# A change to a kernel

A Trainium2 kernel in Tile for eight cores. Each change is traced through the code before it is run; then its result is given, and at the end why.

## The inputs

From the reference program:

~~~python
kernel_name = 'mk_seq_postln_d1_jaxref_r4_aea2b0'
~~~

The reference program's inputs, by name, type and shape, before any split over the cores:

~~~text
L0_attn_x: bfloat16 [8, 512, 256]
L0_attn_w_down_q: bfloat16 [128, 256]
L0_attn_w_down_kv: bfloat16 [128, 256]
L0_attn_w_up_q: bfloat16 [1024, 128]
L0_attn_w_up_k: bfloat16 [1024, 128]
L0_attn_w_up_v: bfloat16 [1024, 128]
L0_attn_w_out: bfloat16 [256, 1024]
L0_attn_ln_scale: bfloat16 [256]
L0_attn_ln_bias: bfloat16 [256]
L0_ffn_w1_w: bfloat16 [1024, 256]
L0_ffn_w1_s: bfloat16 [1024]
L0_ffn_w2_w: bfloat16 [1024, 256]
L0_ffn_w2_s: bfloat16 [1024]
L0_ffn_h1_w: bfloat16 [1024, 1024]
L0_ffn_h1_s: bfloat16 [1024]
L0_ffn_h2_w: bfloat16 [1024, 1024]
L0_ffn_h2_s: bfloat16 [1024]
L0_ffn_w3_w: bfloat16 [256, 1024]
L0_ffn_w3_s: bfloat16 [256]
~~~

## The kernel

This version passes the check below.

~~~python
import numpy as np
import ml_dtypes
from contextlib import ExitStack
from concourse import mybir
BF = mybir.dt.bfloat16
FP16 = mybir.dt.float16
F32 = mybir.dt.float32
AF = mybir.ActivationFunctionType
OP = mybir.AluOpType
AX = mybir.AxisListType
CORES = ("core_a", "core_b", "hbm")
def input_shard_spec():
    return {
        "L0_attn_x": (CORES, None, None),
        "L0_attn_w_out": (None, CORES),
        "L0_ffn_w1_w": (CORES, None),
        "L0_ffn_w2_w": (CORES, None),
        "L0_ffn_h1_w": (CORES, None),
        "L0_ffn_h2_w": (CORES, None),
        "L0_ffn_w3_w": (None, CORES),
    }
def _tables():
    bf = ml_dtypes.bfloat16
    ident = np.eye(128, dtype=np.float32)
    sel = np.zeros((128, 128), np.float32)
    sel[0, :] = 1.0
    sel[64, :] = 1.0
    inv = 1.0 / 10000.0 ** (np.arange(0, 64, 2, dtype=np.float32) / 64)
    ang = np.outer(np.arange(512, dtype=np.float32), inv)
    full_c = np.concatenate([np.cos(ang), np.cos(ang)], -1)[:, ::2]
    full_s = np.concatenate([np.sin(ang), np.sin(ang)], -1)[:, ::2]
    freq = (np.arange(128) % 64) // 2
    cos = full_c.T[freq]
    sin = full_s.T[freq] * np.where(np.arange(128) % 2 == 0, -1.0, 1.0)[:, None]
    a = np.concatenate([ident, 2.0 * ident, sel], 1).astype(bf)
    b = np.concatenate([cos, sin, ident], 1).astype(np.float16)
    return a, b
def kernel(tc, ins, outs):
    nc = tc.nc
    out = outs[0]
    x = ins["L0_attn_x"]
    EPS = 1e-5
    tabA, tabB = _tables()
    tA = nc.inline_tensor(tabA, name="tabA")
    tB = nc.inline_tensor(tabB, name="tabB")
    ET = mybir.EngineType
    with ExitStack() as es:
        cst = es.enter_context(tc.sbuf_pool(name="cst", bufs=1))
        wk = es.enter_context(tc.sbuf_pool(name="wk", bufs=2))
        psx = es.enter_context(tc.psum_pool(name="psx", bufs=1))
        psum_stack = ExitStack()
        pse = psum_stack.enter_context(tc.psum_pool(name="pse", bufs=3))
        psv = psum_stack.enter_context(tc.psum_pool(name="psv", bufs=1))
        def etile(dt=F32):
            return pse.tile([128, 2, 512 if dt == F32 else 1024], dt, tag="e", name="e")
        def vtile(n=512, dt=F32):
            return psv.tile([128, n], dt, tag="v", name="v")
        def xtile(n=512, dt=F32):
            return psx.tile([128, n], dt, tag="x", name="x")
        consts = cst.tile([128, 384], BF, name="consts")
        ident, ident2, sel = [consts[:, i * 128:(i + 1) * 128] for i in range(3)]
        x_sb = cst.tile([128, 4, 256], BF, name="x_sb")
        tab = cst.tile([128, 1152], FP16, name="tab")
        cosT, sinT, ident16 = tab[:, 0:512], tab[:, 512:1024], tab[:, 1024:1152]
        wd = cst.tile([128, 2, 256], BF, name="wd")
        rowsL = cst.tile([4, 128], BF, name="rowsL")
        rows = cst.tile([34, 128], BF, name="rows")
        wup = {nm: cst.tile([128, 8, 128], BF, name="wup_" + nm) for nm in "qkv"}
        nat12 = cst.tile([128, 2, 256], BF, name="nat12")
        nato = cst.tile([128, 2, 128], BF, name="nato")
        nath1 = cst.tile([128, 1024], BF, name="nath1")
        nath2 = cst.tile([128, 1024], BF, name="nath2")
        nat3 = cst.tile([128, 2, 128], BF, name="nat3")
        def row(ap):
            return ap.rearrange("(a b) -> a b", b=128)
        def up(nm):
            return ins["L0_attn_w_up_" + nm][:, :].rearrange("(p c) f -> p c f", p=128)
        es.enter_context(tc.manual_schedule())
        x_r = x[0].rearrange("(c p) f -> p c f", p=128)
        nc.sync.dma_start(out=x_sb[:, 0:2], in_=x_r[:, 0:2])
        nc.sync.dma_start(out=x_sb[:, 2:4], in_=x_r[:, 2:4])
        nc.scalar.dma_start(out=wd[:, 0, :], in_=ins["L0_attn_w_down_q"][:, :])
        nc.sync.dma_start(out=consts[:], in_=tA[:, :])
        nc.scalar.dma_start(out=wd[:, 1, :], in_=ins["L0_attn_w_down_kv"][:, :])
        nc.sync.dma_start(out=rowsL[0:2, :], in_=row(ins["L0_attn_ln_scale"][:]))
        nc.scalar.dma_start(out=tab[:, 1024:1152], in_=tB[:, 1024:1152])
        nc.sync.dma_start(out=rowsL[2:4, :], in_=row(ins["L0_attn_ln_bias"][:]))
        nc.sync.dma_start(out=wup["q"][:], in_=up("q"))
        nc.sync.dma_start(out=wup["k"][:], in_=up("k"))
        nc.sync.dma_start(out=tab[:, 0:1024], in_=tB[:, 0:1024])
        nc.sync.dma_start(out=wup["v"][:], in_=up("v"))
        nc.sync.dma_start(out=nat12[:, 0, :], in_=ins["L0_ffn_w1_w"][:, :])
        nc.sync.dma_start(out=nat12[:, 1, :], in_=ins["L0_ffn_w2_w"][:, :])
        nc.sync.dma_start(out=nato[:], in_=ins["L0_attn_w_out"][:, :].rearrange("(c p) f -> p c f", p=128))
        for i, nm in enumerate(["w1_s", "w2_s", "h1_s", "h2_s"]):
            nc.sync.dma_start(out=rows[8 * i:8 * i + 8, :], in_=row(ins["L0_ffn_" + nm][:]))
        nc.sync.dma_start(out=rows[32:34, :], in_=row(ins["L0_ffn_w3_s"][:]))
        nc.sync.dma_start(out=nath1[:], in_=ins["L0_ffn_h1_w"][:, :])
        nc.sync.dma_start(out=nath2[:], in_=ins["L0_ffn_h2_w"][:, :])
        nc.sync.dma_start(out=nat3[:], in_=ins["L0_ffn_w3_w"][:, :].rearrange("(c p) f -> p c f", p=128))
        wgO = cst.tile([128, 8, 256], BF, name="wgO")
        wgA = cst.tile([128, 8, 512], BF, name="wgA")
        wgB = cst.tile([128, 8, 1024], BF, name="wgB")
        wgC = cst.tile([128, 8, 1280], BF, name="wgC")
        every = [cst.tile([128, 8, n * 256], BF, name=f"every{i}") for i, n in enumerate((2, 1, 1))]
        myO = cst.tile([128, 256], BF, name="myO")
        myA = cst.tile([128, 512], BF, name="myA")
        myB = cst.tile([128, 1024], BF, name="myB")
        myC = cst.tile([128, 1280], BF, name="myC")
        cc = es.enter_context(tc.collective(
            replica_groups=[list(range(8))],
            shared_outs=[wgO[:], wgA[:], wgB[:], wgC[:]] + [e[:] for e in every], sems=7))
        def gather(dst, src, sem):
            inc = cc.remote_dma_broadcast_einops(dst, src, remote_sem=sem, repeat="R p f -> S p R f")
            cc.wait_inc(sem, inc, acquire=[dst])
        warm = cst.tile([128, 512], BF, name="warm")
        nc.vector.memset(warm[:], 0.0)
        mhalf = cst.tile([128, 4], F32, name="mhalf")
        nc.gpsimd.memset(mhalf[:], -0.5)
        one4 = cst.tile([128, 4], F32, name="one4")
        nc.gpsimd.memset(one4[:], 1.0)
        nc.gpsimd.tensor_tensor(one4[:], one4[:], mhalf[:], op=OP.pow)
        mts = [cst.tile([128, 512], BF, name=f"mt{i}") for i in range(2)]
        for m in mts:
            nc.gpsimd.memset(m[:], 0.0)
        v_sb = cst.tile([128, 4, 16, 65], BF, name="v_sb")
        nc.gpsimd.memset(v_sb[:, :, :, 64:65], 1.0)
        def rstd_of(mv, n, tag):
            t = wk.tile([128, n], F32, tag="ve" + tag, name="ve")
            nc.gpsimd.tensor_scalar(t[:], mv, EPS, None, op0=OP.add)
            r = wk.tile([128, n], F32, tag="rs" + tag, name="rs")
            nc.gpsimd.tensor_tensor(r[:], t[:], mhalf[:, 0:n], op=OP.pow)
            return r
        st = cst.tile([128, 4, 6], F32, name="st")
        mv = cst.tile([128, 4, 2], F32, name="mv")
        rs = []
        for hf in range(2):
            for c in (2 * hf, 2 * hf + 1):
                nc.vector.bn_stats(st[:, c, :], x_sb[:, c, :])
            for c in (2 * hf, 2 * hf + 1):
                nc.vector.bn_aggr(mv[:, c, :], st[:, c, :])
            rs.append(rstd_of(mv[:, 2 * hf:2 * hf + 2, 1], 2, f"a{hf}"))
        wps = etile()
        def warm_pe(n):
            for _ in range(n):
                nc.tensor.matmul(wps[:, 0, :], warm[:, 0:128], warm[:], start=True, stop=True)
        warm_pe(8)
        wdT = cst.tile([128, 2, 2, 128], BF, name="wdT")
        scl = cst.tile([128, 4], F32, name="scl")
        pt = vtile(1024, BF)
        for a in range(2):
            for b in range(2):
                o = (a * 2 + b) * 128
                nc.tensor.transpose(pt[:, o:o + 128], wd[:, a, b * 128:(b + 1) * 128], ident)
        nc.tensor.transpose(pt[:, 512:516], rowsL[:], ident[0:4, 0:4])
        nc.scalar.copy(wdT[:].rearrange("p a b f -> p (a b f)"), pt[:, 0:512])
        nc.scalar.copy(scl[:], pt[:, 512:516])
        warm_pe(3)
        xh = cst.tile([128, 4, 256], FP16, name="xh")
        for c in range(4):
            nc.vector.tensor_scalar(xh[:, c, :], x_sb[:, c, :], mv[:, c, 0:1], rs[c // 2][:, c % 2:c % 2 + 1],
                                    op0=OP.subtract, op1=OP.mult)
        wT = {nm: cst.tile([128, 1024], BF, name="wT_" + nm) for nm in ("q", "k")}
        wTs = cst.tile([128, 2, 256], BF, name="wTs")
        pws = {}
        def up_T(nm):
            pws[nm] = etile(BF)[:, 0, :]
            for b in range(8):
                nc.tensor.transpose(pws[nm][:, b * 128:(b + 1) * 128], wup[nm][:, b, :], ident)
        def up_ev(nm, eng, j0, j1):
            src = pws[nm].rearrange("p (c j) -> p c j", c=8)[:, :, j0:j1]
            dst = wT[nm][:].rearrange("p (j c) -> p c j", c=8)[:, :, j0:j1]
            eng(dst, src)
        def up_swap(nm, eng):
            for e in range(2):
                src = pws[nm].rearrange("p (c e j) -> p e c j", c=4, e=2)[:, e, :, 0:32]
                dst = wTs[:, 0 if nm == "q" else 1, :].rearrange("p (j c e) -> p e c j", c=4, e=2)[:, 1 - e]
                eng(dst, src)
        ph = [xtile(512, FP16), etile(FP16)[:, 0, 0:512]]
        for c in range(4):
            for d in range(2):
                nc.tensor.transpose(ph[d][:, c * 128:(c + 1) * 128], xh[:, c, d * 128:(d + 1) * 128], ident16)
        up_T("q")
        up_T("k")
        hT = cst.tile([128, 2, 512], FP16, name="hT")
        nc.scalar.activation(hT[:, 0, :], ph[0], AF.Identity, scale=scl[:, 0:1], bias=scl[:, 2:3])
        nc.vector.tensor_scalar(hT[:, 1, :], ph[1], scl[:, 1:2], scl[:, 3:4], op0=OP.mult, op1=OP.add)
        cT = [cst.tile([128, 512], FP16, name=f"cT{a}") for a in range(2)]
        pc = [xtile(), vtile()]
        for a in range(2):
            for d in range(2):
                nc.tensor.matmul(pc[a][:], wdT[:, a, d, :], hT[:, d, :], start=d == 0, stop=d == 1)
        up_ev("q", nc.scalar.copy, 0, 128)
        up_ev("k", nc.vector.tensor_copy, 0, 32)
        nc.vector.tensor_copy(cT[0][:], pc[0][:])
        up_swap("q", nc.scalar.copy)
        nc.scalar.copy(cT[1][:], pc[1][:])
        up_swap("k", nc.vector.tensor_copy)
        up_ev("k", nc.scalar.copy, 32, 128)
        qkr = [cst.tile([128, 2, 512], FP16, name=f"r{p}") for p in range(8)]
        cb = cosT.unsqueeze(1).broadcast_to([128, 2, 512])
        sb = sinT.unsqueeze(1).broadcast_to([128, 2, 512])
        AB = {}
        def proj(p, i, ps, swapped=False):
            nm = ("q", "k")[i]
            w = wTs[:, i, p * 128:(p + 1) * 128] if swapped else wT[nm][:, p * 128:(p + 1) * 128]
            nc.tensor.matmul(ps, w, cT[i][:], start=True, stop=True)
        def ab_tiles(p):
            AB[p] = [wk.tile([128, 2, 512], FP16, tag=t, name=t) for t in ("A", "B", "t1", "t2")]
        def stage_P(p, i, ps):
            if i == 0:
                ab_tiles(p)
            A, B = AB[p][0:2]
            proj(p, i, ps)
            nc.scalar.copy(A[:, i, :], ps)
            if i == 1:
                for e in range(2):
                    nc.sync.dma_start(out=B[e:128:2], in_=A[1 - e:128:2])
        def rope_t1(p):
            (nc.vector if p in (1, 2, 3, 5) else nc.gpsimd).tensor_tensor(AB[p][2][:], AB[p][0][:], cb, op=OP.mult)
        def rope_r(p):
            A, B, t1, t2 = AB[p]
            nc.gpsimd.tensor_tensor(t2[:], B[:], sb, op=OP.mult)
            nc.gpsimd.tensor_tensor(qkr[p][:], t1[:], t2[:], op=OP.add)
        ab_tiles(0)
        A, B, t1, t2 = AB[0]
        pAq, pBq, pAk, pBk = vtile(), etile(), etile(), xtile()
        proj(0, 0, pAq[:])
        proj(0, 0, pBq[:, 0, :], True)
        proj(0, 1, pAk[:, 0, :])
        proj(0, 1, pBk[:], True)
        nc.scalar.copy(A[:, 1, :], pAk[:, 0, :])
        nc.scalar.copy(B[:, 1, :], pBk[:])
        nc.vector.tensor_tensor(t1[:, 0, :], pAq[:], cosT, op=OP.mult)
        nc.vector.tensor_tensor(t2[:, 0, :], pBq[:, 0, :], sinT, op=OP.mult)
        nc.vector.tensor_tensor(qkr[0][:, 0, :], t1[:, 0, :], t2[:, 0, :], op=OP.add)
        nc.vector.tensor_tensor(t1[:, 1, :], A[:, 1, :], cosT, op=OP.mult)
        nc.vector.tensor_tensor(t2[:, 1, :], B[:, 1, :], sinT, op=OP.mult)
        nc.vector.tensor_tensor(qkr[0][:, 1, :], t1[:, 1, :], t2[:, 1, :], op=OP.add)
        ab_tiles(1)
        pA, pB = etile(), etile()
        for i in range(2):
            proj(1, i, pA[:, i, :])
        for i in range(2):
            proj(1, i, pB[:, i, :], True)
        nc.scalar.copy(AB[1][0][:].rearrange("p a b -> p (a b)"), pA[:].rearrange("p a b -> p (a b)"))
        nc.scalar.copy(AB[1][1][:].rearrange("p a b -> p (a b)"), pB[:].rearrange("p a b -> p (a b)"))
        mxs = {}
        def stage_M(p, c):
            r = qkr[p]
            s = etile()
            for h in range(2):
                nc.tensor.matmul(s[:, h, :], r[h * 64:(h + 1) * 64, 0, c:512:4],
                                 r[h * 64:(h + 1) * 64, 1, :], start=True, stop=True)
            if c == 0:
                mxs[p] = wk.tile([128, 2, 4], BF, tag="mx", name="mx")
            nc.vector.tensor_reduce(mxs[p][:, :, c], s[:], axis=AX.X, op=OP.max, negate=True)
        def stage_MT(p):
            for h in range(2):
                nc.sync.dma_start(out=mts[p % 2][64 * h:64 * h + 1, :].rearrange("o (p c) -> o p c", c=4),
                                  in_=mxs[p][:, h, :])
        pTs = {}
        def stage_E(p, c, defer=False):
            r = qkr[p]
            if c == 0:
                pTs[p] = wk.tile([128, 4, 2, 512], BF, tag="pT", name="pT")
            pT = pTs[p]
            ss = etile()
            for h in range(2):
                nc.tensor.matmul(ss[:, h, :], r[h * 64:(h + 1) * 64, 1, c * 128:(c + 1) * 128],
                                 r[h * 64:(h + 1) * 64, 0, :], start=True, stop=False)
            for h in range(2):
                nc.tensor.matmul(ss[:, h, :], sel[h * 64:(h + 1) * 64, :],
                                 mts[p % 2][h * 64:(h + 1) * 64, :], start=False, stop=True)
            def ex():
                nc.scalar.activation(pT[:, c], ss[:], AF.Exp, scale=0.125)
            if defer:
                return ex
            ex()
        at = cst.tile([128, 4, 1024], BF, name="at")
        atT = cst.tile([128, 8, 512], BF, name="atT")
        avs = {}
        def stage_V(p, i):
            h, half = i // 2, i % 2
            hh = 2 * p + h
            if half == 0:
                avs[hh] = vtile()
            av = avs[hh][:, 0:260].rearrange("p (c f) -> p c f", c=4)
            for c in (2 * half, 2 * half + 1):
                for k in range(4):
                    nc.tensor.matmul(av[:, c, :], pTs[p][:, k, h, c * 128:(c + 1) * 128],
                                     v_sb[:, k, hh, :], start=k == 0, stop=k == 3)
        def stage_N(p, h):
            hh = 2 * p + h
            av = avs[hh][:, 0:260].rearrange("p (c f) -> p c f", c=4)
            rc = wk.tile([128, 4, 1], F32, tag="rc", name="rc")
            nc.vector.reciprocal(rc[:], av[:, :, 64:65])
            nc.vector.tensor_tensor(at[:, :, hh * 64:(hh + 1) * 64], av[:, :, 0:64],
                                    rc[:].broadcast_to([128, 4, 64]), op=OP.mult)
        def stage_AT(p):
            pa = xtile(512, BF)
            for c in range(4):
                nc.tensor.transpose(pa[:, c * 128:(c + 1) * 128], at[:, c, p * 128:(p + 1) * 128], ident)
            nc.scalar.copy(atT[:, p, :], pa[:])
        sclF = cst.tile([128, 34], F32, name="sclF")
        def share(dst_tile, off, blocks):
            n = len(blocks)
            p = xtile(512, BF)
            for j, b in enumerate(blocks):
                nc.tensor.transpose(p[:, j * 128:(j + 1) * 128], b, ident)
            nc.scalar.copy(dst_tile[:, off:off + n * 128], p[:, 0:n * 128])
        def share_rows():
            p = xtile(64, BF)
            nc.tensor.transpose(p[:, 0:34], rows[:], ident[0:34, 0:34])
            nc.scalar.copy(sclF[:], p[:, 0:34])
        def nh(t, i):
            return [t[:, j * 128:(j + 1) * 128] for j in range(4 * i, 4 * i + 4)]
        n3s = cst.tile([128, 2, 128], BF, name="n3s")
        def scale_w3():
            for a in range(2):
                nc.scalar.activation(n3s[:, a, :], nat3[:, a, :], AF.Identity, scale=sclF[:, 32 + a:33 + a])
        def share_w3():
            share(myC, 1024, [n3s[:, 0, :], n3s[:, 1, :]])
        wvT = cst.tile([128, 1024], BF, name="wvT")
        def v_up():
            pv = xtile(1024, BF)
            for b in range(8):
                nc.tensor.transpose(pv[:, b * 128:(b + 1) * 128], wup["v"][:, b, :], ident)
            nc.scalar.copy(wvT[:].rearrange("p (m c) -> p c m", c=8), pv[:].rearrange("p (c m) -> p c m", c=8))
        def v_proj(c):
            for hf in range(2):
                p = (xtile if hf else vtile)()
                nc.tensor.matmul(p[:], cT[1][:, c * 128:(c + 1) * 128], wvT[:, hf * 512:(hf + 1) * 512],
                                 start=True, stop=True)
                nc.scalar.copy(v_sb[:, c, hf * 8:(hf + 1) * 8, 0:64], p[:].rearrange("p (h f) -> p h f", h=8))
        stage_P(2, 0, vtile()[:])
        stage_P(2, 1, xtile()[:])
        rope_t1(1)
        rope_r(1)
        stage_M(0, 0)
        stage_M(0, 1)
        stage_M(0, 2)
        v_up()
        stage_P(3, 0, vtile()[:])
        stage_M(0, 3)
        stage_MT(0)
        stage_P(3, 1, xtile()[:])
        rope_t1(2)
        rope_r(2)
        v_proj(0)
        stage_M(1, 0)
        v_proj(1)
        stage_M(1, 1)
        v_proj(2)
        stage_M(1, 2)
        stage_E(0, 0)
        stage_M(1, 3)
        stage_MT(1)
        stage_E(0, 1)
        rope_t1(3)
        rope_r(3)
        v_proj(3)
        stage_M(2, 0)
        stage_E(0, 2)
        stage_P(4, 0, vtile()[:])
        stage_P(4, 1, xtile()[:])
        rope_t1(4)
        rope_r(4)
        stage_E(0, 3)
        stage_M(2, 1)
        share_rows()
        def P(p, i):
            return lambda: stage_P(p, i, xtile()[:])
        def rope(p):
            rope_t1(p)
            rope_r(p)
        def AT(p):
            return lambda: stage_AT(p)
        def shareO():
            share(myO, 0, [nato[:, 0, :], nato[:, 1, :]])
            gather(wgO[:], myO[:], cc.sems[0])
        def shareA():
            share(myA, 0, [nat12[:, a, b * 128:(b + 1) * 128] for a in range(2) for b in range(2)])
            gather(wgA[:], myA[:], cc.sems[1])
            gather(wgB[:], myB[:], cc.sems[2])
            gather(wgC[:], myC[:], cc.sems[3])
        misc = {
            (1, 0): P(5, 0), (1, 1): P(5, 1), (1, 2): P(6, 0), (1, 3): P(6, 1),
            (2, 0): P(7, 0), (2, 1): AT(0), (2, 3): P(7, 1),
            (3, 0): lambda: share(myB, 0, nh(nath1, 0)),
            (3, 1): AT(1), (3, 2): scale_w3,
            (3, 3): lambda: share(myB, 512, nh(nath1, 1)),
            (4, 0): share_w3, (4, 1): AT(2), (4, 3): lambda: share(myC, 0, nh(nath2, 0)),
            (5, 0): lambda: share(myC, 512, nh(nath2, 1)), (5, 1): AT(3), (5, 3): shareO,
            (6, 1): AT(4), (6, 3): shareA, (7, 1): AT(5),
        }
        t1s = {(1, 2): 5, (2, 2): 6, (3, 2): 7}
        yo, rs2 = {}, {}
        def out_proj(c, js):
            if 0 in js:
                yo[c] = xtile(256)[:] if c == 0 else ftile(tag="f")[:]
                nc.tensor.matmul(yo[c], ident2, x_sb[:, c, :], start=True, stop=False)
            for j in js:
                nc.tensor.matmul(yo[c], atT[:, j, c * 128:(c + 1) * 128], wgO[:, j, :],
                                 start=False, stop=j == 7)
        seq = [(p, c) for p in range(8) for c in range(4)]
        for p in range(1, 8):
            for i in range(4):
                s = 4 * p + i
                if s + 6 < len(seq):
                    stage_M(*seq[s + 6])
                stage_E(p, i)
                if i == 1 and p < 7:
                    stage_MT(p + 1)
                if (p, i) in t1s:
                    rope(t1s[(p, i)])
                stage_V(p - 1, i)
                if i % 2 == 1:
                    stage_N(p - 1, i // 2)
                f = misc.get((p, i))
                if f:
                    f()
        out_proj(0, range(6))
        psum_stack.close()
        psf = es.enter_context(tc.psum_pool(name="psf", bufs=4))
        pss = es.enter_context(tc.psum_pool(name="pss", bufs=3))
        turn = [0]
        def ftile(n=256, dt=F32, tag=None):
            if tag is None:
                tag = "fsfsfsf"[turn[0] % 7]
                turn[0] += 1
            return (psf if tag == "f" else pss).tile([128, n], dt, tag=tag, name=tag)
        epst = cst.tile([128, 1], F32, name="epst")
        nc.gpsimd.memset(epst[:], EPS)
        scr = cst.tile([128, 1], F32, name="scr")
        nc.scalar.activation(scr[:], epst[:], AF.Sqrt)
        def rstd_act(mv, n, tag):
            sd = cst.tile([128, n], F32, name="sd" + tag)
            nc.scalar.activation(sd[:], mv, AF.Sqrt, bias=epst[:], scale=1.0)
            return sd
        def rstd_inv(sd, n, tag):
            r = cst.tile([128, n], F32, name="ri" + tag)
            nc.vector.reciprocal(r[:], sd[:])
            return r
        x1 = cst.tile([128, 4, 256], BF, name="x1")
        x1T = cst.tile([128, 2, 512], BF, name="x1T")
        mv2 = cst.tile([128, 4, 2], F32, name="mv2")
        rc7 = cst.tile([128, 4, 2, 1], F32, name="rc7")
        def tail_V(c):
            pV = ftile(130, tag="s")
            for h in range(2):
                for k in range(4):
                    nc.tensor.matmul(pV[:, h * 65:(h + 1) * 65], pTs[7][:, k, h, c * 128:(c + 1) * 128],
                                     v_sb[:, k, 14 + h, :], start=k == 0, stop=k == 3)
            pVh = pV[:].rearrange("p (h f) -> p h f", h=2)
            nc.vector.reciprocal(rc7[:, c], pVh[:, :, 64:65])
            nc.vector.tensor_tensor(at[:, c, 896:1024].rearrange("p (h f) -> p h f", h=2),
                                    pVh[:, :, 0:64], rc7[:, c].broadcast_to([128, 2, 64]), op=OP.mult)
        def tail_T(c, eng):
            pa = ftile(128, BF, tag="s")
            nc.tensor.transpose(pa[:], at[:, c, 896:1024], ident)
            eng(atT[:, 7, c * 128:(c + 1) * 128], pa[:])
        def ln_stats(c):
            s = wk.tile([128, 6], F32, tag="st2", name="st2")
            nc.vector.bn_stats(s[:], yo[c])
            nc.vector.bn_aggr(mv2[:, c, :], s[:])
        def ln_apply(c):
            nc.vector.tensor_scalar(x1[:, c, :], yo[c], mv2[:, c, 0:1], rs2[c // 2][:, c % 2:c % 2 + 1],
                                    op0=OP.subtract, op1=OP.mult)
        def x1_T(c, eng):
            px = ftile(256, BF, tag="s")
            for d in range(2):
                nc.tensor.transpose(px[:, d * 128:(d + 1) * 128], x1[:, c, d * 128:(d + 1) * 128], ident)
            eng(x1T[:, :, c * 128:(c + 1) * 128], px[:].rearrange("p (d f) -> p d f", d=2))
        tail_V(0)
        tail_V(1)
        pa = ftile(512, BF, tag="s")
        for c in range(4):
            nc.tensor.transpose(pa[:, c * 128:(c + 1) * 128], at[:, c, 768:896], ident)
        nc.vector.tensor_copy(atT[:, 6, :], pa[:])
        out_proj(1, range(6))
        tail_T(0, nc.vector.tensor_copy)
        tail_T(1, nc.vector.tensor_copy)
        tail_V(2)
        tail_V(3)
        out_proj(0, [6, 7])
        ln_stats(0)
        out_proj(1, [6, 7])
        ln_stats(1)
        tail_T(2, nc.scalar.copy)
        tail_T(3, nc.scalar.copy)
        sd2 = rstd_act(mv2[:, 0:2, 1], 2, "b")
        nc.scalar.activation(scr[:], epst[:], AF.Silu)
        rs2[0] = rstd_inv(sd2, 2, "b")
        ln_apply(0)
        ln_apply(1)
        out_proj(2, range(8))
        x1_T(0, nc.vector.tensor_copy)
        x1_T(1, nc.vector.tensor_copy)
        out_proj(3, range(8))
        ln_stats(2)
        ln_stats(3)
        rs2[1] = rstd_of(mv2[:, 2:4, 1], 2, "b")
        s1v, s2v, h1v, h2v = [sclF[:, 8 * i:8 * i + 8] for i in range(4)]
        G = wk.tile([128, 8, 512], BF, tag="pT", name="G")
        H1 = wk.tile([128, 8, 512], BF, tag="pT", name="H1")
        H2 = G
        mv3 = cst.tile([128, 4, 2], F32, name="mv3")
        y = cst.tile([128, 4, 256], BF, name="y")
        def hs(t):
            return slice(t * 256, t * 256 + 256)
        def ffn_G(t, o):
            pp = [ftile(), ftile()]
            for j in range(2):
                for d in range(2):
                    nc.tensor.matmul(pp[j][:], wgA[:, o, 256 * j + d * 128:128 + 256 * j + d * 128],
                                     x1T[:, d, hs(t)], start=d == 0, stop=d == 1)
            sa = wk.tile([128, 256], BF, tag="sa", name="sa")
            nc.scalar.activation(sa[:], pp[0][:], AF.Silu, scale=s1v[:, o:o + 1])
            nc.vector.scalar_tensor_tensor(G[:, o, hs(t)], pp[1][:], s2v[:, o:o + 1], sa[:],
                                           op0=OP.mult, op1=OP.mult)
        def ffn_H(a, b, src, dst, wg, sv):
            n = b - a
            def mm(pp, o, ks):
                for k in ks:
                    nc.tensor.matmul(pp[:, 0:n], wg[:, o, k * 128:(k + 1) * 128], src[:, k, a:b],
                                     start=k == 0, stop=k == 7)
            def ev(pp, o):
                nc.scalar.activation(dst[:, o, a:b], pp[:, 0:n], AF.Gelu, scale=sv[:, o:o + 1])
            pps = [ftile() for _ in range(4)]
            for o in range(4):
                mm(pps[o], o, range(7))
            for o in range(4):
                mm(pps[o], o, [7])
                ev(pps[o], o)
            for o in range(4, 8):
                pp = ftile()
                mm(pp, o, range(8))
                ev(pp, o)
        yps, rs3 = {}, {}
        def ffn_w3(c):
            yt = ftile()
            yp = yt[:]
            nc.tensor.matmul(yp, ident, x1[:, c, :], start=True, stop=False)
            for k in range(8):
                nc.tensor.matmul(yp, H2[:, k, c * 128:(c + 1) * 128], wgC[:, k, 1024:1280], start=False, stop=k == 7)
            yps[c] = yt
        def fin_stats(c, act=False):
            s = wk.tile([128, 6], F32, tag="st2", name="st2")
            nc.vector.bn_stats(s[:], yps[c][:])
            nc.vector.bn_aggr(mv3[:, c, :], s[:])
            if act:
                rs3[c] = rstd_inv(rstd_act(mv3[:, c, 1:2], 1, "t"), 1, "t")
            else:
                rs3[c] = rstd_of(mv3[:, c, 1:2], 1, "c")
        def fin_y(c):
            nc.vector.tensor_scalar(y[:, c, :], yps[c][:], mv3[:, c, 0:1], rs3[c][:], op0=OP.subtract, op1=OP.mult)
        def fin_out(i, c0, n):
            gather(every[i][:], y[:, c0:c0 + n, :].rearrange("p c f -> p (c f)"), cc.sems[4 + i])
            for c in range(n):
                nc.sync.dma_start(out=out[:, (c0 + c) * 128:(c0 + c + 1) * 128, :].rearrange("r p f -> p r f"),
                                  in_=every[i][:, :, c * 256:(c + 1) * 256])
        for o in range(8):
            ffn_G(0, o)
        ln_apply(2)
        ln_apply(3)
        ffn_H(0, 256, G, H1, wgB, h1v)
        x1_T(2, nc.vector.tensor_copy)
        x1_T(3, nc.vector.tensor_copy)
        ffn_H(0, 256, H1, H2, wgC, h2v)
        ffn_G(1, 0)
        ffn_G(1, 1)
        ffn_w3(0)
        fin_stats(0)
        for o in range(2, 8):
            ffn_G(1, o)
        fin_y(0)
        ffn_w3(1)
        fin_stats(1)
        fin_y(1)
        fin_out(0, 0, 2)
        ffn_H(256, 384, G, H1, wgB, h1v)
        ffn_H(256, 384, H1, H2, wgC, h2v)
        ffn_w3(2)
        fin_stats(2)
        fin_y(2)
        fin_out(1, 2, 1)
        ffn_H(384, 512, G, H1, wgB, h1v)
        ffn_H(384, 512, H1, H2, wgC, h2v)
        nc.scalar.activation(scr[:], epst[:], AF.Sqrt)
        ffn_w3(3)
        fin_stats(3, act=True)
        fin_y(3)
        fin_out(2, 3, 1)
~~~

## The check

Each version is built for the chip and then run in the instruction-level simulator with its race detector on. The run must end, and the outputs must be finite and agree with the reference within bounds. A version can fail by a data race, a semaphore race, a deadlock, NaN or inf, wrong values, a read of memory that it has not written, or a refusal by the build. The simulator fills memory that was never written with NaN and refuses most reads of bytes that still belong to an earlier tile. Tile gives a tile its slot at its first write; tiles of one tag take their slots in the order in which the code first writes them, while other ready work may be reordered; a deadlock over slots is found when the kernel is built. The race detector takes semaphore waits and drains, with what follows from them, as order. Queue order serves between TensorE's matmuls and transposes, except in the row-tile case below; on another engine it does not order a compute instruction's write after an earlier compute instruction's read, whatever the distance. It also counts as data races, when nothing orders them, two engines on one PSUM bank and 32-partition quadrant, reads included; two matmuls from different row tiles of one tiling mode into one bank and quadrant; and two Pool instructions in which different Q7 cores both read or both write the same 16 partitions, the cores being counted from each operand's start partition. A wait on an engine's compute instruction covers its earlier compute instructions. Most reads of SBUF or PSUM bytes last written under another tensor's name are refused, padding included.

## Change 1, to the kernel above

~~~diff
--- before.py
+++ after.py
@@ -12,12 +12,6 @@
 def input_shard_spec():
     return {
         "L0_attn_x": (CORES, None, None),
-        "L0_attn_w_out": (None, CORES),
-        "L0_ffn_w1_w": (CORES, None),
-        "L0_ffn_w2_w": (CORES, None),
-        "L0_ffn_h1_w": (CORES, None),
-        "L0_ffn_h2_w": (CORES, None),
-        "L0_ffn_w3_w": (None, CORES),
     }
 def _tables():
     bf = ml_dtypes.bfloat16
@@ -64,17 +58,17 @@
         cosT, sinT, ident16 = tab[:, 0:512], tab[:, 512:1024], tab[:, 1024:1152]
         wd = cst.tile([128, 2, 256], BF, name="wd")
         rowsL = cst.tile([4, 128], BF, name="rowsL")
-        rows = cst.tile([34, 128], BF, name="rows")
-        wup = {nm: cst.tile([128, 8, 128], BF, name="wup_" + nm) for nm in "qkv"}
-        nat12 = cst.tile([128, 2, 256], BF, name="nat12")
-        nato = cst.tile([128, 2, 128], BF, name="nato")
-        nath1 = cst.tile([128, 1024], BF, name="nath1")
-        nath2 = cst.tile([128, 1024], BF, name="nath2")
-        nat3 = cst.tile([128, 2, 128], BF, name="nat3")
+        rows = cst.tile([32, 128], BF, name="rows")
+        wT = {nm: cst.tile([128, 1024], BF, name="wT_" + nm) for nm in "qkv"}
+        wTs = cst.tile([128, 2, 256], BF, name="wTs")
+        wgO = cst.tile([128, 8, 256], BF, name="wgO")
+        wgA = cst.tile([128, 2, 2, 1024], BF, name="wgA")
+        wgB = cst.tile([128, 8, 8, 128], BF, name="wgB")
+        wgC = cst.tile([128, 8, 8, 128], BF, name="wgC")
+        wg3 = cst.tile([128, 8, 256], BF, name="wg3")
+        s3 = cst.tile([128, 256], BF, name="s3")
         def row(ap):
             return ap.rearrange("(a b) -> a b", b=128)
-        def up(nm):
-            return ins["L0_attn_w_up_" + nm][:, :].rearrange("(p c) f -> p c f", p=128)
         es.enter_context(tc.manual_schedule())
         x_r = x[0].rearrange("(c p) f -> p c f", p=128)
         nc.sync.dma_start(out=x_sb[:, 0:2], in_=x_r[:, 0:2])
@@ -84,32 +78,33 @@
         nc.scalar.dma_start(out=wd[:, 1, :], in_=ins["L0_attn_w_down_kv"][:, :])
         nc.sync.dma_start(out=rowsL[0:2, :], in_=row(ins["L0_attn_ln_scale"][:]))
         nc.scalar.dma_start(out=tab[:, 1024:1152], in_=tB[:, 1024:1152])
+        nc.scalar.dma_start(out=tab[:, 0:1024], in_=tB[:, 0:1024])
         nc.sync.dma_start(out=rowsL[2:4, :], in_=row(ins["L0_attn_ln_bias"][:]))
-        nc.sync.dma_start(out=wup["q"][:], in_=up("q"))
-        nc.sync.dma_start(out=wup["k"][:], in_=up("k"))
-        nc.sync.dma_start(out=tab[:, 0:1024], in_=tB[:, 0:1024])
-        nc.sync.dma_start(out=wup["v"][:], in_=up("v"))
-        nc.sync.dma_start(out=nat12[:, 0, :], in_=ins["L0_ffn_w1_w"][:, :])
-        nc.sync.dma_start(out=nat12[:, 1, :], in_=ins["L0_ffn_w2_w"][:, :])
-        nc.sync.dma_start(out=nato[:], in_=ins["L0_attn_w_out"][:, :].rearrange("(c p) f -> p c f", p=128))
+        for nm in "qkv":
+            nc.sync.dma_start_transpose(out=wT[nm][:], in_=ins["L0_attn_w_up_" + nm][:, :])
         for i, nm in enumerate(["w1_s", "w2_s", "h1_s", "h2_s"]):
             nc.sync.dma_start(out=rows[8 * i:8 * i + 8, :], in_=row(ins["L0_ffn_" + nm][:]))
-        nc.sync.dma_start(out=rows[32:34, :], in_=row(ins["L0_ffn_w3_s"][:]))
-        nc.sync.dma_start(out=nath1[:], in_=ins["L0_ffn_h1_w"][:, :])
-        nc.sync.dma_start(out=nath2[:], in_=ins["L0_ffn_h2_w"][:, :])
-        nc.sync.dma_start(out=nat3[:], in_=ins["L0_ffn_w3_w"][:, :].rearrange("(c p) f -> p c f", p=128))
-        wgO = cst.tile([128, 8, 256], BF, name="wgO")
-        wgA = cst.tile([128, 8, 512], BF, name="wgA")
-        wgB = cst.tile([128, 8, 1024], BF, name="wgB")
-        wgC = cst.tile([128, 8, 1280], BF, name="wgC")
+        nc.sync.dma_start(out=s3[:], in_=ins["L0_ffn_w3_s"][:].rearrange("(o f) -> o f", o=1).broadcast_to([128, 256]))
+        def load_wide(dst, nm):
+            for i in range(2):
+                yield lambda i=i: nc.sync.dma_start_transpose(
+                    out=dst[:, 4 * i:4 * i + 4, :], in_=ins[nm][:, i * 512:(i + 1) * 512])
+        def load_rows(dst, nm):
+            for i in range(2):
+                yield lambda i=i: nc.sync.dma_start_transpose(
+                    out=dst[:, :, i * 512:(i + 1) * 512], in_=ins[nm][i * 512:(i + 1) * 512, :])
+        def load_blocks(dst, nm):
+            for o in range(8):
+                yield lambda o=o: nc.sync.dma_start_transpose(
+                    out=dst[:, o], in_=ins[nm][o * 128:(o + 1) * 128, :])
+        loads = [*load_wide(wgO, "L0_attn_w_out"), *load_rows(wgA[:, 0], "L0_ffn_w1_w"),
+                 *load_rows(wgA[:, 1], "L0_ffn_w2_w"), *load_wide(wg3, "L0_ffn_w3_w"),
+                 *load_blocks(wgB, "L0_ffn_h1_w"), *load_blocks(wgC, "L0_ffn_h2_w")]
+        def load(n):
+            for f in loads[:n]:
+                f()
+            del loads[:n]
         every = [cst.tile([128, 8, n * 256], BF, name=f"every{i}") for i, n in enumerate((2, 1, 1))]
-        myO = cst.tile([128, 256], BF, name="myO")
-        myA = cst.tile([128, 512], BF, name="myA")
-        myB = cst.tile([128, 1024], BF, name="myB")
-        myC = cst.tile([128, 1280], BF, name="myC")
-        cc = es.enter_context(tc.collective(
-            replica_groups=[list(range(8))],
-            shared_outs=[wgO[:], wgA[:], wgB[:], wgC[:]] + [e[:] for e in every], sems=7))
         def gather(dst, src, sem):
             inc = cc.remote_dma_broadcast_einops(dst, src, remote_sem=sem, repeat="R p f -> S p R f")
             cc.wait_inc(sem, inc, acquire=[dst])
@@ -160,28 +155,17 @@
         for c in range(4):
             nc.vector.tensor_scalar(xh[:, c, :], x_sb[:, c, :], mv[:, c, 0:1], rs[c // 2][:, c % 2:c % 2 + 1],
                                     op0=OP.subtract, op1=OP.mult)
-        wT = {nm: cst.tile([128, 1024], BF, name="wT_" + nm) for nm in ("q", "k")}
-        wTs = cst.tile([128, 2, 256], BF, name="wTs")
-        pws = {}
-        def up_T(nm):
-            pws[nm] = etile(BF)[:, 0, :]
-            for b in range(8):
-                nc.tensor.transpose(pws[nm][:, b * 128:(b + 1) * 128], wup[nm][:, b, :], ident)
-        def up_ev(nm, eng, j0, j1):
-            src = pws[nm].rearrange("p (c j) -> p c j", c=8)[:, :, j0:j1]
-            dst = wT[nm][:].rearrange("p (j c) -> p c j", c=8)[:, :, j0:j1]
-            eng(dst, src)
-        def up_swap(nm, eng):
+        def up_swap(i):
+            src = wT["qk"[i]][:, 0:256].rearrange("p (j e) -> p j e", e=2)
+            dst = wTs[:, i, :].rearrange("p (j e) -> p j e", e=2)
             for e in range(2):
-                src = pws[nm].rearrange("p (c e j) -> p e c j", c=4, e=2)[:, e, :, 0:32]
-                dst = wTs[:, 0 if nm == "q" else 1, :].rearrange("p (j c e) -> p e c j", c=4, e=2)[:, 1 - e]
-                eng(dst, src)
+                nc.gpsimd.tensor_copy(dst[:, :, 1 - e], src[:, :, e])
         ph = [xtile(512, FP16), etile(FP16)[:, 0, 0:512]]
         for c in range(4):
             for d in range(2):
                 nc.tensor.transpose(ph[d][:, c * 128:(c + 1) * 128], xh[:, c, d * 128:(d + 1) * 128], ident16)
-        up_T("q")
-        up_T("k")
+        up_swap(0)
+        up_swap(1)
         hT = cst.tile([128, 2, 512], FP16, name="hT")
         nc.scalar.activation(hT[:, 0, :], ph[0], AF.Identity, scale=scl[:, 0:1], bias=scl[:, 2:3])
         nc.vector.tensor_scalar(hT[:, 1, :], ph[1], scl[:, 1:2], scl[:, 3:4], op0=OP.mult, op1=OP.add)
@@ -190,13 +174,8 @@
         for a in range(2):
             for d in range(2):
                 nc.tensor.matmul(pc[a][:], wdT[:, a, d, :], hT[:, d, :], start=d == 0, stop=d == 1)
-        up_ev("q", nc.scalar.copy, 0, 128)
-        up_ev("k", nc.vector.tensor_copy, 0, 32)
         nc.vector.tensor_copy(cT[0][:], pc[0][:])
-        up_swap("q", nc.scalar.copy)
         nc.scalar.copy(cT[1][:], pc[1][:])
-        up_swap("k", nc.vector.tensor_copy)
-        up_ev("k", nc.scalar.copy, 32, 128)
         qkr = [cst.tile([128, 2, 512], FP16, name=f"r{p}") for p in range(8)]
         cb = cosT.unsqueeze(1).broadcast_to([128, 2, 512])
         sb = sinT.unsqueeze(1).broadcast_to([128, 2, 512])
@@ -222,6 +201,7 @@
             A, B, t1, t2 = AB[p]
             nc.gpsimd.tensor_tensor(t2[:], B[:], sb, op=OP.mult)
             nc.gpsimd.tensor_tensor(qkr[p][:], t1[:], t2[:], op=OP.add)
+        load(4)
         ab_tiles(0)
         A, B, t1, t2 = AB[0]
         pAq, pBq, pAk, pBk = vtile(), etile(), etile(), xtile()
@@ -302,35 +282,15 @@
             for c in range(4):
                 nc.tensor.transpose(pa[:, c * 128:(c + 1) * 128], at[:, c, p * 128:(p + 1) * 128], ident)
             nc.scalar.copy(atT[:, p, :], pa[:])
-        sclF = cst.tile([128, 34], F32, name="sclF")
-        def share(dst_tile, off, blocks):
-            n = len(blocks)
-            p = xtile(512, BF)
-            for j, b in enumerate(blocks):
-                nc.tensor.transpose(p[:, j * 128:(j + 1) * 128], b, ident)
-            nc.scalar.copy(dst_tile[:, off:off + n * 128], p[:, 0:n * 128])
+        sclF = cst.tile([128, 32], F32, name="sclF")
         def share_rows():
             p = xtile(64, BF)
-            nc.tensor.transpose(p[:, 0:34], rows[:], ident[0:34, 0:34])
-            nc.scalar.copy(sclF[:], p[:, 0:34])
-        def nh(t, i):
-            return [t[:, j * 128:(j + 1) * 128] for j in range(4 * i, 4 * i + 4)]
-        n3s = cst.tile([128, 2, 128], BF, name="n3s")
-        def scale_w3():
-            for a in range(2):
-                nc.scalar.activation(n3s[:, a, :], nat3[:, a, :], AF.Identity, scale=sclF[:, 32 + a:33 + a])
-        def share_w3():
-            share(myC, 1024, [n3s[:, 0, :], n3s[:, 1, :]])
-        wvT = cst.tile([128, 1024], BF, name="wvT")
-        def v_up():
-            pv = xtile(1024, BF)
-            for b in range(8):
-                nc.tensor.transpose(pv[:, b * 128:(b + 1) * 128], wup["v"][:, b, :], ident)
-            nc.scalar.copy(wvT[:].rearrange("p (m c) -> p c m", c=8), pv[:].rearrange("p (c m) -> p c m", c=8))
+            nc.tensor.transpose(p[:, 0:32], rows[:], ident[0:32, 0:32])
+            nc.scalar.copy(sclF[:], p[:, 0:32])
         def v_proj(c):
             for hf in range(2):
                 p = (xtile if hf else vtile)()
-                nc.tensor.matmul(p[:], cT[1][:, c * 128:(c + 1) * 128], wvT[:, hf * 512:(hf + 1) * 512],
+                nc.tensor.matmul(p[:], cT[1][:, c * 128:(c + 1) * 128], wT["v"][:, hf * 512:(hf + 1) * 512],
                                  start=True, stop=True)
                 nc.scalar.copy(v_sb[:, c, hf * 8:(hf + 1) * 8, 0:64], p[:].rearrange("p (h f) -> p h f", h=8))
         stage_P(2, 0, vtile()[:])
@@ -340,7 +300,6 @@
         stage_M(0, 0)
         stage_M(0, 1)
         stage_M(0, 2)
-        v_up()
         stage_P(3, 0, vtile()[:])
         stage_M(0, 3)
         stage_MT(0)
@@ -376,23 +335,10 @@
             rope_r(p)
         def AT(p):
             return lambda: stage_AT(p)
-        def shareO():
-            share(myO, 0, [nato[:, 0, :], nato[:, 1, :]])
-            gather(wgO[:], myO[:], cc.sems[0])
-        def shareA():
-            share(myA, 0, [nat12[:, a, b * 128:(b + 1) * 128] for a in range(2) for b in range(2)])
-            gather(wgA[:], myA[:], cc.sems[1])
-            gather(wgB[:], myB[:], cc.sems[2])
-            gather(wgC[:], myC[:], cc.sems[3])
         misc = {
             (1, 0): P(5, 0), (1, 1): P(5, 1), (1, 2): P(6, 0), (1, 3): P(6, 1),
             (2, 0): P(7, 0), (2, 1): AT(0), (2, 3): P(7, 1),
-            (3, 0): lambda: share(myB, 0, nh(nath1, 0)),
-            (3, 1): AT(1), (3, 2): scale_w3,
-            (3, 3): lambda: share(myB, 512, nh(nath1, 1)),
-            (4, 0): share_w3, (4, 1): AT(2), (4, 3): lambda: share(myC, 0, nh(nath2, 0)),
-            (5, 0): lambda: share(myC, 512, nh(nath2, 1)), (5, 1): AT(3), (5, 3): shareO,
-            (6, 1): AT(4), (6, 3): shareA, (7, 1): AT(5),
+            (3, 1): AT(1), (4, 1): AT(2), (5, 1): AT(3), (6, 1): AT(4), (7, 1): AT(5),
         }
         t1s = {(1, 2): 5, (2, 2): 6, (3, 2): 7}
         yo, rs2 = {}, {}
@@ -412,6 +358,8 @@
                 stage_E(p, i)
                 if i == 1 and p < 7:
                     stage_MT(p + 1)
+                if i != 1:
+                    load(1)
                 if (p, i) in t1s:
                     rope(t1s[(p, i)])
                 stage_V(p - 1, i)
@@ -420,6 +368,7 @@
                 f = misc.get((p, i))
                 if f:
                     f()
+        nc.gpsimd.tensor_tensor(wg3[:], wg3[:], s3[:].unsqueeze(1).broadcast_to([128, 8, 256]), op=OP.mult)
         out_proj(0, range(6))
         psum_stack.close()
         psf = es.enter_context(tc.psum_pool(name="psf", bufs=4))
@@ -430,6 +379,9 @@
                 tag = "fsfsfsf"[turn[0] % 7]
                 turn[0] += 1
             return (psf if tag == "f" else pss).tile([128, n], dt, tag=tag, name=tag)
+        cc = es.enter_context(tc.collective(
+            replica_groups=[list(range(8))],
+            shared_outs=[e[:] for e in every], sems=3))
         epst = cst.tile([128, 1], F32, name="epst")
         nc.gpsimd.memset(epst[:], EPS)
         scr = cst.tile([128, 1], F32, name="scr")
@@ -513,7 +465,7 @@
             pp = [ftile(), ftile()]
             for j in range(2):
                 for d in range(2):
-                    nc.tensor.matmul(pp[j][:], wgA[:, o, 256 * j + d * 128:128 + 256 * j + d * 128],
+                    nc.tensor.matmul(pp[j][:], wgA[:, j, d, o * 128:(o + 1) * 128],
                                      x1T[:, d, hs(t)], start=d == 0, stop=d == 1)
             sa = wk.tile([128, 256], BF, tag="sa", name="sa")
             nc.scalar.activation(sa[:], pp[0][:], AF.Silu, scale=s1v[:, o:o + 1])
@@ -523,7 +475,7 @@
             n = b - a
             def mm(pp, o, ks):
                 for k in ks:
-                    nc.tensor.matmul(pp[:, 0:n], wg[:, o, k * 128:(k + 1) * 128], src[:, k, a:b],
+                    nc.tensor.matmul(pp[:, 0:n], wg[:, o, k, :], src[:, k, a:b],
                                      start=k == 0, stop=k == 7)
             def ev(pp, o):
                 nc.scalar.activation(dst[:, o, a:b], pp[:, 0:n], AF.Gelu, scale=sv[:, o:o + 1])
@@ -543,7 +495,7 @@
             yp = yt[:]
             nc.tensor.matmul(yp, ident, x1[:, c, :], start=True, stop=False)
             for k in range(8):
-                nc.tensor.matmul(yp, H2[:, k, c * 128:(c + 1) * 128], wgC[:, k, 1024:1280], start=False, stop=k == 7)
+                nc.tensor.matmul(yp, H2[:, k, c * 128:(c + 1) * 128], wg3[:, k, :], start=False, stop=k == 7)
             yps[c] = yt
         def fin_stats(c, act=False):
             s = wk.tile([128, 6], F32, tag="st2", name="st2")
@@ -556,7 +508,7 @@
         def fin_y(c):
             nc.vector.tensor_scalar(y[:, c, :], yps[c][:], mv3[:, c, 0:1], rs3[c][:], op0=OP.subtract, op1=OP.mult)
         def fin_out(i, c0, n):
-            gather(every[i][:], y[:, c0:c0 + n, :].rearrange("p c f -> p (c f)"), cc.sems[4 + i])
+            gather(every[i][:], y[:, c0:c0 + n, :].rearrange("p c f -> p (c f)"), cc.sems[i])
             for c in range(n):
                 nc.sync.dma_start(out=out[:, (c0 + c) * 128:(c0 + c + 1) * 128, :].rearrange("r p f -> p r f"),
                                   in_=every[i][:, :, c * 256:(c + 1) * 256])
~~~

### Trace

1. The hunks, in order.
 - `input_shard_spec` keeps only `L0_attn_x`, so six weights arrive whole.
 - `rows` shrinks from 34 to 32 partitions. `wup`, `nat*` and `my*` go. `wT` gains "v", `wgA`/`wgB`/`wgC` change shape, and `wg3` and `s3` are new.
 - The cos/sin load moves to the scalar queue. `dma_start_transpose` on sync loads `wT`. `s3` is a broadcast load. `loads` is a list of lambdas drained by `load(n)`.
 - `up_T`/`up_ev` go. `up_swap` becomes Pool copies from `wT` to `wTs`.
 - `load(4)` comes before the first projection, and `load(1)` in the main loop at `i != 1`.
 - `share*`, `v_up`, `scale_w3` and three weight gather stages go. `v_proj` reads `wT["v"]`.
 - A Pool multiply scales `wg3` in place.
 - `tc.collective` moves after the second PSUM pools open, with three shared outputs and `sems=3`. The semaphore index becomes `cc.sems[i]`.
 - `ffn_G`, `ffn_H` and `ffn_w3` index the new layouts.

2. Full shapes. The old `nat12[:, 0, :]` was [128,256] from a row shard, so w1 and w2 are [1024,256] whole. `nath1` [128,1024] gives h1 and h2 as [1024,1024]. `nato` and `nat3` came from [256,128] column shards, so w_out and w3 are [256,1024]. Every slice in the loaders (512 of 1024 rows or columns, 128-row blocks) is in range.

3. Is `wT` in the same column order? Formerly `wup[p, c]` was row 8p+c, its transpose gave block c column p, and `up_ev` stored at `(j c)`, which is column 8j+c. Column r therefore held row r. The plain transpose of [1024,128] into [128,1024] also puts row r in column r. `wvT` used `(m c)`, the same order. This closes for q, k and v.

4. Is the swap right? Old: block c=2c'+e and j give column 8j+2c'+e, written to 8j+2c'+(1-e). Hence neighbouring columns were exchanged over columns 0..255. New: `src[:, :, e]` goes to `dst[:, :, 1 - e]` over 128 pairs. Column 0 goes to 1, column 1 to 0, column 255 to 254. Only p=0 and p=1 use `swapped=True`, reaching columns 0..255. Both operands are bf16 in SBUF, legal on Pool, and each core stays on its own partitions. Closed.

5. Does each weight layout agree, the transposed row index being split as block then partition?
 - `wgO[:, j, :]`: columns j*128.. of w_out transposed, 256 outputs. i=0 fills j 0..3, i=1 fills j 4..7. This equals the gathered rank j block.
 - `wgA[:, j, d, o*128:...]`: [512,256] transposed is 256×512, stored [128,2,512], so element (p,d,r) is w[r, d*128+p]. Rows o*128.. then match the former rank o, column `256*j + d*128`.
 - `wgB[:, o, k, :]`: block o is [128,1024], its transpose [1024,128] stored [128,8,128], giving h1[o*128+m, k*128+p]. The former `nh` blocks were the same for rank o, block k. `wgC` likewise for h2.
 - `wg3[:, k, :]`: as `wgO`, equal to the former `wgC[:, k, 1024:1280]` before scaling.
 The three-dimensional destination is taken in its natural block-major order. The builder's code for that is not printed.

6. Is the w3 scale on the right axis? Formerly `n3s` scaled partition p of half a, that is output feature a*128+p, before transposition. That feature is now the free index 0..255. `s3` holds the 256 scales on every partition, and `.unsqueeze(1).broadcast_to([128, 8, 256])` repeats them over k. The product rounds to bf16 as before. A source may repeat in a DMA. The in-place write has the same access pattern as its input, with no shift. Closed.

7. Are all loads issued before use? Count: 2+2+2+2+8+8 = 24. `load(4)` issues both `wgO` parts and both w1 parts. The loop has seven p values, each with i = 0, 2, 3: 21 calls for 20 remaining entries. p=1 issues w2's two and the first of w3; p=2 starts with the second of w3. The twenty-first call slices an empty list and does nothing. `wg3` is complete in program order before the Pool multiply, and `wgB`/`wgC` before `ffn_H`. Tile draws the waits from these tile accesses. The default arguments `i=i` and `o=o` bind each trip correctly.

8. Are the transposes legal? The Trainium skill asks for HWDGE, an SBUF destination, 2-byte elements, partition counts a multiple of 16 and 32-byte alignment. All are issued from sync. Weights were loaded by non-casting sync DMAs into BF tiles, so they are bf16. Destination offsets are multiples of 256 or 1024 bytes or more. No other queue transposes, so the two-stream corruption does not arise.

9. Could a transpose meet a remote write? The Trainium skill warns of a hang there. The collective is now created after all 24 loads are traced, and its three gathers are near the end. Tile serializes transposes against remote-DMA sends. The `gather` closure reads `cc` when called, after its assignment. `fin_out` uses i = 0, 1, 2 against `sems=3`, each once, so no semaphore carries two gathers. How the collective signals readiness is not printed.

10. PSUM slots. Tag "e" has three slots of two banks: six, plus one each for "v" and "x". First writes are now `wps`, `ph[1]`, `pBq`, `pAk`, `pA`. `pAk` takes the slot of `wps`, whose last write is `warm_pe(3)` earlier. `pA` waits on `ph[1]`, read by vector into `hT`, earlier. Tag "v": `pt`, `pc[1]`, `pAq`; `pc[1]` is read by `cT[1]` first. Tag "x": `ph[0]`, `pc[0]`, `pBk`; each reader precedes. The removed `share` and `v_up` tiles only drop "x" users. No cycle.

11. Queue order. Pool meets `up_swap` before the ropes and waits there only for q and k loads, which wait on no compute instruction. Sync's `load(4)` targets fresh tiles. Later `load(1)` calls write fresh tiles too, so sync cannot block on a slot at these calls. The B copies and `stage_MT` behind them wait on A and `mxs` alone. The cos/sin load on the scalar queue also waits on no compute instruction. No deadlock.

12. `rows` is filled by four loads of eight partitions, 0..31, and transposed with `ident[0:32, 0:32]`. `sclF` has 32 columns, read by `s1v` to `h2v`. No name `n3s` or `wvT` remains. SBUF falls: the natural-layout and `my*` tiles outweigh `wg3` and `s3`.

13. Weighing: layouts, counts, slots and writers all close. The riskiest new access is the transpose into three-dimensional destinations beside the late collective; `out=dst[:, o]` with [128,8,128] against a [128,1024] source gives the layout that `wg[:, o, k, :]` reads. What remains is builder behaviour not printed. The forecast is a pass.

Verdict before the run: it passes the check (chance of passing: 77 in 100).

### Result

The version passed the check.

## Why change 1 passed

A near version failed with a data race:

~~~text
   bass_rust.RaceCondition: Serialization hazard on a cycle of cores: each core sends the next a remote DMA, all can be in flight at once, and on each core one crossbar transpose can be in flight together with the DMA that arrives and the one it sends.
   core 0 > core 1: I-148 (complete once core 1's semaphore $255 >= 8); core 1's transpose I-989 (complete once core 1's semaphore $106 >= 144)
   core 1 > core 0: I-148 (complete once core 0's semaphore $255 >= 12); core 0's transpose I-989 (complete once core 0's semaphore $106 >= 144)
~~~

From that version to this one:

~~~diff
--- before.py
+++ after.py
@@ -106,7 +106,4 @@
             del loads[:n]
         every = [cst.tile([128, 8, n * 256], BF, name=f"every{i}") for i, n in enumerate((2, 1, 1))]
-        cc = es.enter_context(tc.collective(
-            replica_groups=[list(range(8))],
-            shared_outs=[e[:] for e in every], sems=3))
         def gather(dst, src, sem):
             inc = cc.remote_dma_broadcast_einops(dst, src, remote_sem=sem, repeat="R p f -> S p R f")
@@ -383,4 +380,7 @@
                 turn[0] += 1
             return (psf if tag == "f" else pss).tile([128, n], dt, tag=tag, name=tag)
+        cc = es.enter_context(tc.collective(
+            replica_groups=[list(range(8))],
+            shared_outs=[e[:] for e in every], sems=3))
         epst = cst.tile([128, 1], F32, name="epst")
         nc.gpsimd.memset(epst[:], EPS)
~~~

The easiest place to break is the overlap of crossbar transposes with remote writes. Hunk 3 introduces `nc.sync.dma_start_transpose`, and `load(4)` (hunk 6) and `load(1)` (hunk 10) spread 24 of them from the first projections into the main loop.

The rule comes from the message and from the Trainium skill's page on hangs. Remote writes, semaphore-only ones included, must not close a cycle of cores in which each core's transpose can be in flight with the write that arrives and the one it sends.

The near version opened `tc.collective` just after `every`, before these loads were issued. Its message pairs remote DMA I-148, completing on semaphore $255, with transpose I-989, between cores 0 and 1 both ways. I-148 is likely the collective's opening signal, since every `gather` comes much later; I-989 is likely one of the deferred loads.

Hunk 12 creates `cc` after `psum_stack.close()`, when all 27 transposes (three for `wT`, 24 in `loads`) have been traced. Tile serializes transposes against remote sends, so each core's sends likely follow its own transposes, and no core has both in flight. The kernel before the change opened `cc` early as well, but contained no crossbar transpose. The skill measured such an overlap on trn2 as a hard DMA hang; this kernel was not run on a chip.

The trace in hindsight. The forecast was right. Step 9 decided it: the collective is "created after all 24 loads are traced".

Its next support, "Tile serializes transposes against remote-DMA sends", does not suffice regardless of position: the near version was also built by Tile and was reported. Step 9 left "How the collective signals readiness" open, on lines not printed; the result does not show how it signals, only that its signals raised no fault in the simulator.

Step 1 is false in "three weight gather stages": the dropped shared outputs `wgO`, `wgA`, `wgB`, `wgC` make four gathers, as seven semaphores becoming three confirms.

Step 11 is false in "wait on A and `mxs` alone": B comes from `wk` with `bufs=2` and `mts` alternates by `p % 2`, so both copies also wait for earlier readers.

To carry over. When a change adds crossbar transposes to a multi-core kernel, check where the collective is opened as well as where it gathers: its first remote signals must not be able to overlap transposes traced after it on cores that write to each other.
